# A change to a kernel

A Trainium2 kernel in raw Bass. Each change is traced through the code before it is run; then its result is given, and at the end why.

## The inputs

From the reference program:

~~~python
kernel_name = 'mk_adj_seq_d1_adj_r2_26f61b'
~~~

The reference program's inputs, by name, type and shape:

~~~text
x: float32 [4096, 256]
adj: int32 [4096, 4096]
L0_gnn_Wq: float32 [256, 256]
L0_gnn_bq: float32 [256]
L0_gnn_Wk: float32 [256, 256]
L0_gnn_bk: float32 [256]
L0_gnn_Wv: float32 [256, 256]
L0_gnn_bv: float32 [256]
L0_gnn_Wo: float32 [256, 256]
L0_gnn_bo: float32 [256]
L0_gnn_W1: float32 [1024, 256]
L0_gnn_b1: float32 [1024]
L0_gnn_W2: float32 [256, 1024]
L0_gnn_b2: float32 [256]
L0_gnn_ln1_g: float32 [256]
L0_gnn_ln1_b: float32 [256]
L0_gnn_ln2_g: float32 [256]
L0_gnn_ln2_b: float32 [256]
~~~

## The kernel

This version passes the check below. Parts that the changes do not touch are left out, as marked.

~~~python
from contextlib import ExitStack
import concourse.bass as bass
from concourse import mybir
ALU = mybir.AluOpType
ACT = mybir.ActivationFunctionType
F32 = mybir.dt.float32
I32 = mybir.dt.int32
U32 = mybir.dt.uint32
AX_X = mybir.AxisListType.X
P = 128
N = 4096
D = 256
# ... lines 13 to 16 left out
TILES = N // P
GROUP = 4
GROUPS = TILES // GROUP
KC = D // P
# ... lines 21 to 24 left out
BANK = 512
BANKS = 8
FOUND = 8
EDGES = [[0, 27, 94, 203, 353, 543, 774, 1047, 1360, 1713, 2108, 2544, 3020, 3537, N],
         [0, 448, 1792, N], [0, 448, 1792, N], [0, 1024, N]] + [[0, 1024, N]] * 4 + [[0, N]] * (TILES - 8)
ROOM = [16] + [8] * (TILES - 1)
CHUNKS = [1] + [2] * 7 + [3] * 4 + [2] * (TILES - 12)
NSEG = [len(e) - 1 for e in EDGES]
# ... lines 33 to 40 stand in the diff
        out.append(out[-1] + v)
    return out
KV_AT = [0, NCH[0], 0, NCH[2]] + [NCH[2] + NCH[3], NCH[0], 0, NCH[2]] * (TILES // GROUP - 1)
# ... lines 44 to 46 left out
class At:
# ... lines 48 to 50 left out
        self.g0 = g0 + j // GROUP
        self.rep = GROUP * self.g0 + self.j
        self.par = self.rep % 2
# ... lines 54 to 67 left out
    def next(self):
        return At(self.g, self.j + 1, self.g0)
def build(nc, x, xT, adj, wqkvT, bq, bk, bqkv, woT, bo, w1T, b1, w2T, b2, g1, be1, g2, be2, out):
    with ExitStack() as ctx:
        def sb(name, shape, dt=F32):
            return ctx.enter_context(nc.sbuf_tensor(name, shape, dt))
        def sem(name):
            return ctx.enter_context(nc.semaphore(name))
        def flat(ap):
            return ap.rearrange("p a b -> p (a b)")
        ps = ctx.enter_context(nc.psum_tensor("ps", [P, BANKS, BANK], F32))
        QE, SMALL, ELL, POST, ME, ACC = 0, 2, 3, 4, 6, 7
# ... lines 80 to 83 left out
        bias_qkv = sb("bias_qkv", [P, 3 * D])
# ... lines 85 to 87 left out
        rows = {n: sb("row_" + n, [P, D]) for n in ("bo", "b2", "g1", "be1", "g2", "be2")}
        ident = sb("ident", [P, P])
        not_ident = sb("not_ident", [P, P])
        before = sb("before", [P, P])
# ... lines 92 to 100 left out
        q_all = sb("q_all", [P, TILES, D])
        kv_dram = nc.dram_tensor("kv_table", (N, 2 * D), F32, kind="Internal").ap()
        kv_self = [sb(f"kv_self{i}", [P, 2 * D]) for i in range(2)]
        WORDS = FOUND + 2
        adj_buf = [sb(f"adj_buf{i}", [P, N + FOUND], I32) for i in range(2)]
# ... lines 106 to 124 left out
        kv_slots = sb("kv_slots", [P, NCH[0] + NCH[1], 2 * D])
# ... lines 126 to 137 left out
        s_const = sem("s_const")
# ... lines 139 to 144 left out
        s_qkv_ps = sem("s_qkv_ps")
        s_qkv_raw = sem("s_qkv_raw")
        s_qkv = sem("s_qkv")
        s_kv_out = [sem("s_kv_out0"), sem("s_kv_out1")]
# ... lines 149 to 164 left out
        onehot_ready = sem("onehot_ready")
# ... lines 166 to 182 left out
        acc_ps = sem("acc_ps")
        recip_ready = sem("recip_ready")
        ctx_ready = sem("ctx_ready")
# ... lines 186 to 193 stand in the diff
            "ffT": [P, FC, GROUP * P], "stats": [P, GROUP, 6], "mv": [P, GROUP, 2], "rstd": [P, GROUP], "spare": [P, 1],
        }
        x_h1 = sb("post_x_h1", [P, 2, GROUP, D])
# ... lines 197 to 204 stand in the diff
        lots = words + NCH[0] * P
        picked_of = [ff_flat[:, lots:lots + NCH[0] * ROOM[0]], picked[:]]
        absent_of = [ff_flat[:, lots + NCH[0] * ROOM[0]:lots + 2 * NCH[0] * ROOM[0]], absent[:]]
        onehot_of = [x_h1[:].rearrange("p a b c -> p (a b c)")[:, 0:NCH[0] * P].rearrange("p (c n) -> p c n", n=P),
                     onehot[0][:], onehot[1][:]]
        gKT = q_all[:].rearrange("p t d -> p (t d)").rearrange("p (k n) -> p k n", k=KC)
# ... lines 211 to 218 stand in the diff
        gV = g_small[:, KC * P + 8 * P:KC * P + 8 * P + TILES * DK].rearrange("p (t d) -> p t d", d=DK)
        gstat = sb("gstat", [P, 4])
        gpost = {"g": 1, **{n: (v[:, 0:1] if n in ("ctx", "x", "h1", "stats", "mv", "rstd") else v) for n, v in views.items()},
                 **post_signals("g_")}
        gpost["ctxT"] = post_buffers["ctxT"][:, :, 0:P]
        gpost["ffT"] = post_buffers["ffT"][:, :, 0:P]
# ... lines 225 to 229 left out
        CONSTS = 18
# ... lines 231 to 235 left out
        def wait(eng, s, value):
            if not isinstance(value, int) or value > 0:
                eng.wait_ge(s, value)
# ... lines 239 to 243 left out
        def lists(q, u):
            if q.rep == 0:
                return first_idx[:, u, :]
            at = unit_range(q) + u - NSEG[0]
            return flat(idx_all[:, bass.ds(at, 1), :]) if not isinstance(at, int) else idx_all[:, at, :]
        def kv(q):
# ... lines 250 to 262 stand in the diff
            for u in reversed(range(q.nseg)):
                lo, hi = cols[u], cols[u + 1]
                part = a[:, lo:hi + FOUND]
# ... lines 266 to 288 left out
        def count_act(act, q):
            act.wait_ge(diag_clear, q.t + 1)
            wait(act, counted, q.t)
            for u in range(q.nseg):
                lo, hi = EDGES[q.rep][u], EDGES[q.rep][u + 1]
                last = nc.scalar.activation(counted_out[:, lo:hi], adj_buf[q.par][:, lo:hi], ACT.Copy,
                                            accum_out=per_unit(counts, q, u))
            last.then_inc(counted, 1)
# ... lines 297 to 301 left out
        def starts_over(dve, g, g0):
            dve.wait_ge(counted, (g + 1) * GROUP)
            if g0 == 0:
                n0 = NSEG[0]
                nc.vector.tensor_scalar(over[:, 0:n0], counts[:, 0:n0], float(ROOM[0]), None, ALU.is_gt)
                n = U_AT[GROUP]
                nc.vector.tensor_scalar(over[:, n0:n], counts[:, n0:n], float(FOUND), None, ALU.is_gt).then_inc(over_ready, 1)
            else:
                c, n = units_of(counts, g, g0)
                nc.vector.tensor_scalar(units_of(over, g, g0)[0], c, float(FOUND), None, ALU.is_gt).then_inc(over_ready, 1)
        def starts_pe(pe, g, g0):
            c, n = units_of(counts, g, g0)
            pe.wait_ge(over_ready, g + 1)
            wait(pe, starts_ready, g)
            if isinstance(g, int):
                pe.wait_ge(counted, (g + 1) * GROUP)
            nc.tensor.matmul(ps[:, SMALL, 0:n], before[:], c, start=True, stop=True)
            nc.tensor.matmul(ps[:, SMALL, n:2 * n], all_ones[:], c, start=True, stop=True)
            nc.tensor.matmul(ps[:, SMALL, 2 * n:3 * n], all_ones[:], units_of(over, g, g0)[0], start=True, stop=True).then_inc(starts_ps, 1)
        def starts_dve(dve, g, g0):
# ... lines 322 to 324 left out
            nc.vector.tensor_scalar(mid, c, -0.5, 0.5, ALU.mult, ALU.add).then_inc(starts_link, 1)
# ... lines 326 to 335 left out
            else:
                there = bass.ds(at - NSEG[0], n) if not isinstance(at, int) else slice(at - NSEG[0], at - NSEG[0] + n)
                here = bass.ds(at, n) if not isinstance(at, int) else slice(at, at + n)
                nc.vector.tensor_copy(idx_all[:, there, FOUND], small[:, 0:n])
                nc.vector.tensor_tensor(bad[:, 0, here], small[:, n:2 * n], holds[:, here], ALU.is_gt)
# ... lines 341 to 348 stand in the diff
                last = nc.scalar.activation(flat(rt_of[buf(q)])[:, u * w:(u + 1) * w], edge_no[:, 0:w], ACT.Abs,
                                            bias=per_unit(neg_mid, q, u))
            last.then_inc(distance, 1)
        def rt_dve(dve, q):
            dve.wait_ge(distance, q.t + 1)
            for u in range(q.nseg):
                w = q.per * P
                part = flat(rt_of[buf(q)])[:, u * w:(u + 1) * w]
                last = nc.vector.tensor_scalar(part, part, per_unit(half, q, u), None, ALU.is_le)
            last.then_inc(rt_ready, 1)
        def lists_pe(pe, q, prefixes):
            pe.wait_ge(rt_ready, q.t + 1)
            pe.wait_ge(starts_ready, prefixes)
            wait(pe, onehot_ready, q.t)
            w = q.room + 2
            for c in range(q.nch):
                last = nc.tensor.matmul(ps[:, SMALL, c * w:(c + 1) * w], rt_of[buf(q)][:, c, :], lists(q, c // q.per),
                                        start=True, stop=True)
            last.then_inc(lists_ps, 1)
        def hot(q):
            return slot_hot[q.par][:, 0:q.nch * q.room].rearrange("p (c k) -> p c k", k=q.room)
        def cols_dve(dve, q):
            w = q.room + 2
            at = ps[:, SMALL, 0:q.nch * w].rearrange("p (c w) -> p c w", w=w)
            dve.wait_ge(lists_ps, q.t + 1)
            slots = slot_of[q.par][:, 0:q.nch]
            nc.vector.tensor_tensor(slots.rearrange("p (u c) -> p u c", c=q.per),
                                    edge_col[:, 0:q.per].unsqueeze(1).to_broadcast([P, q.nseg, q.per]),
                                    at[:, :, q.room].rearrange("p (u c) -> p u c", c=q.per), ALU.subtract).then_inc(slots_ready, 1)
            nc.vector.tensor_copy(row_of[q.par][:, 0:q.nch], at[:, :, q.room + 1])
            dve.wait_ge(slots_ready, q.t + 1)
            nc.vector.tensor_tensor(hot(q), slot_no[:, 0:q.room].unsqueeze(1).to_broadcast([P, q.nch, q.room]),
                                    slots.unsqueeze(2).to_broadcast([P, q.nch, q.room]), ALU.is_equal).then_inc(hot_ready, 1)
            dve.wait_ge(hot_ready, q.t + 1)
            wait(dve, cols_ready, q.t)
            pick = picked_of[1 if q.rep else 0][:, 0:q.nch * q.room].rearrange("p (c k) -> p c k", k=q.room)
            nc.vector.tensor_tensor(pick, hot(q), at[:, :, 0:q.room], ALU.mult).then_inc(picked_ready, 1)
            dve.wait_ge(picked_ready, q.t + 1)
            with nc.allow_low_precision(reason="one whole number below 4096 and zeros"):
                nc.vector.tensor_reduce(col_of[q.par][:, 0:q.nch], pick, AX_X, ALU.add).then_inc(cols_ready, 1)
        def onehot_dve(dve, q):
            wait(dve, acc_ps, q.t - 1)
            for c in range(q.nch):
                last = nc.vector.tensor_scalar(onehot_of[buf(q)][:, c, :], row_1[:], row_of[q.par][:, c:c + 1], None, ALU.is_equal)
            last.then_inc(onehot_ready, 1)
        def gather_pool(pool, q):
# ... lines 395 to 397 left out
            else:
                wait(pool, acc_ps, q.t - 3)
# ... lines 400 to 405 left out
        def self_load(act, q):
            wait(act, acc_ps, q.t - 1)
            rows_at = bass.ds(q.t * P, P) if not isinstance(q.t, int) else slice(q.t * P, (q.t + 1) * P)
# ... lines 409 to 422 left out
        def scores_dve(dve, q):
            dve.wait_ge(gathered[q.par], (q.total(G_AT) + q.nch) * 16)
            for bank, c0, n, place, number in fills(q):
                dve.wait_ge(qe_ps, number + 1)
                wait(dve, scores_ready, number if place == 0 else number - 1)
                nc.vector.tensor_tensor(product[place % 2][:, 0:n, :], ps[:, bank, 0:n * D].rearrange("p (c d) -> p c d", d=D),
                                        kv(q)[:, c0:c0 + n, 0:D], ALU.mult).then_inc(product_ready, 1)
                dve.wait_ge(product_ready, number + 1)
                if c0 == 0:
                    wait(dve, below_ready, q.t - 1)
                nc.vector.tensor_reduce(s_e[q.par][:, c0:c0 + n, :].rearrange("p c h -> p (c h)"),
                                        product[place % 2][:, 0:n, :].rearrange("p c (h d) -> p (c h) d", d=DK), AX_X, ALU.add
                                        ).then_inc(scores_ready, 1)
# ... lines 436 to 448 left out
        def ell_pe(pe, q):
# ... lines 450 to 452 left out
            for u in range(q.nseg):
                for c in range(q.per):
                    k = u * q.per + c
                    bank, off = ELL + u * w // BANK, u * w % BANK
# ... lines 457 to 517 left out
        def post_store(sp, q, n, t):
            sp.wait_ge(q["final"], n + 1)
            sp.dma_start(out_rows[:, bass.ds(t, q["g"]), :] if not isinstance(t, int) else out_rows[:, t:t + q["g"], :], q["h1"]
                         ).then_inc(q["stored"], 16)
# ... lines 522 to 531 left out
        def post_pe_attn(pe, q, n, bank):
# ... lines 533 to 537 left out
            last.then_inc(q["attn_ps"], 1)
        def post_pe_h1(pe, q, n, bank):
            pe.wait_ge(q["h1_done"], n + 1)
            transposed(pe, q["h1"], q["g"], bank, q["h1T_ps"])
        def post_pe_ff(pe, q, n, bank, fs):
            for f in fs:
                if f == 0:
                    pe.wait_ge(q["h1T"], n + 1)
                if f >= 2:
                    pe.wait_ge(q["ff"], n * FC + f - 1)
                for k in range(KC):
                    last = nc.tensor.matmul(ps[:, bank + f % 2, 0:q["g"] * P], w1[:, k, f * P:(f + 1) * P], q["ctxT"][:, k, :],
                                            start=(k == 0), stop=(k == KC - 1))
                last.then_inc(q["ff_ps"], 1)
        def post_pe_out(pe, q, n, bank, js):
            for j in js:
                if j == 0:
                    pe.wait_ge(q["ff"], (n + 1) * FC)
# ... lines 556 to 558 left out
                if j == q["g"] - 1:
                    last.then_inc(q["out_ps"], 1)
        def post_act_copy(act, q, n, bank, ready, done):
            w = KC * q["g"] * P
            act.wait_ge(q[ready], n + 1)
            src = flat(ps[:, bank:bank + (w + BANK - 1) // BANK, :])[:, 0:w]
            nc.scalar.copy(q["ctxT"], src.rearrange("p (k n) -> p k n", k=KC)).then_inc(q[done], 1)
        def post_act_ff(act, q, n, bank, fs):
            for f in fs:
                act.wait_ge(q["ff_ps"], n * FC + f + 1)
                nc.scalar.activation(q["ffT"][:, f, :], ps[:, bank + f % 2, 0:q["g"] * P], ACT.Relu,
                                     bias=bias_1T[:, f:f + 1]).then_inc(q["ff"], 1)
        def post_dve_sum(dve, q, n, bank, k):
# ... lines 572 to 574 left out
            ps_ready, other, add, res, mv_done = ((q["attn_ps"], q["x_biased"], q["x"], q["res1"], q["mv1"]) if k == 0 else
# ... lines 576 to 578 left out
            if k == 0:
                wait(dve, q["stored"], n * 16)
            nc.vector.tensor_tensor(flat(q["h1"]), src, flat(add), ALU.add).then_inc(res, 1)
            dve.wait_ge(res, n + 1)
            for j in range(g):
                last = nc.vector.bn_stats(q["stats"][:, j, :], q["h1"][:, j, :])
            last.then_inc(q["link"], 1)
            dve.wait_ge(q["link"], n * 2 + 1 + k)
            nc.vector.memset(q["spare"], 0.0)
            for j in range(g):
                last = nc.vector.bn_aggr(q["mv"][:, j, :], q["stats"][:, j, :])
# ... lines 590 to 599 stand in the diff
            pool.wait_ge(q["x_loaded"], (n + 1) * 16)
            nc.gpsimd.tensor_tensor(q["x"], q["x"], wide("bo", q["g"]), ALU.add).then_inc(q["x_biased"], 1)
        def post_pool_rstd(pool, q, n, k):
# ... lines 603 to 616 stand in the diff
        def general_sync(sp):
            with sp.Fori(0, GROUPS) as c:
                sp.wait_ge(s_gkt, c * KC)
                sp.dma_start(gXT, xT_cols[:, :, bass.ds(c * GROUP * P, GROUP * P)]).then_inc(s_gx, 16)
            with sp.Fori(0, TILES) as t:
                sp.wait_ge(s_gqt_ps, t)
                sp.dma_start(gx, xT_cols[:, :, bass.ds(t * P, P)]).then_inc(s_gxq, 16)
                sp.wait_ge(s_gmask, t)
                sp.dma_start(gadj, adj[bass.ds(t * P, P), :]).then_inc(s_gadj, 16)
                for h in range(HEADS):
                    sp.wait_ge(s_gpv, t * HEADS + h)
                    sp.dma_start(gV, kv_dram.rearrange("(t p) d -> p t d", p=P)[:, :, D + h * DK:D + (h + 1) * DK]).then_inc(s_gv, 16)
                post_load(sp, gpost, t, t)
                post_store(sp, gpost, t, t)
            sp.wait_ge(gpost["stored"], TILES * 16)
        def general_pool(pool):
# ... lines 633 to 642 stand in the diff
                    act.wait_ge(s_gkt_ps, c * KC + part + 1)
                    nc.scalar.activation(gKT[:, part, bass.ds(c * GROUP * P, GROUP * P)], ps[:, part, :], ACT.Identity,
                                         bias=bias_kT[:, part:part + 1]).then_inc(s_gkt, 1)
            with act.Fori(0, TILES) as t:
# ... lines 647 to 651 left out
                for h in range(HEADS):
# ... lines 653 to 656 left out
                    for part in range(PT_PARTS):
                        act.wait_ge(s_gpt_ps, n * PT_PARTS + part + 1)
                        nc.scalar.copy(gPT, flat(ps[:, 0:PT_TILES * P // BANK, :])).then_inc(s_gpt, 1)
# ... lines 660 to 662 left out
        def general_pe(pe):
            with pe.Fori(0, GROUPS) as c:
                pe.wait_ge(s_gx, (c + 1) * 16)
                pe.wait_ge(s_gkt, c * KC)
# ... lines 667 to 671 left out
            pe.wait_ge(s_gkt, GROUPS * KC)
            with pe.Fori(0, TILES) as t:
                pe.wait_ge(gpost["res2"], t)
# ... lines 675 to 708 left out
        def general_dve(dve):
            with dve.Fori(0, TILES) as t:
                dve.wait_ge(s_gadj, (t + 1) * 16)
                nc.vector.tensor_tensor(gadj[:, bass.ds(t * P, P)], gadj[:, bass.ds(t * P, P)], ident[:], ALU.add).then_inc(s_gdiag, 1)
                dve.wait_ge(s_gdiag, t + 1)
                nc.vector.tensor_scalar(gmask, gadj, 0.0, NEG, ALU.is_equal, ALU.mult).then_inc(s_gmask, 1)
                dve.wait_ge(s_gmask, t + 1)
                for h in range(HEADS):
                    n = t * HEADS + h
                    dve.wait_ge(s_gscores, n + 1)
                    nc.vector.tensor_tensor(gS, flat(ps[:]), gmask, ALU.add).then_inc(s_gmasked, 1)
# ... lines 720 to 722 left out
                    nc.vector.tensor_scalar(gstat[:, 1:2], gstat[:, 0:1], -SCALE, None, ALU.mult).then_inc(s_gnm, 1)
# ... lines 724 to 727 left out
                    nc.vector.tensor_scalar(gpost["ctx"][:, 0, h * DK:(h + 1) * DK], ps[:, BANKS - 1, 0:DK], gstat[:, 3:4], None,
                                            ALU.mult).then_inc(s_gctx, 1)
# ... lines 730 to 733 left out
        def general(eng, path):
            eng.wait_ge(flag_ready, 1)
            eng.wait_ge(post["stored"], GROUPS * 16)
            raised = eng.value_load(flag[0:1, 0:1], min_val=0, max_val=1)
            with eng.If(raised > 0):
# ... lines 739 to 748 stand in the diff
        def _(sp):
            def load_adj(q):
                wait(sp, extracted, q.t - 1)
                wait(sp, counted, q.t - 1)
                rows_at = bass.ds(q.t * P, P) if not isinstance(q.t, int) else slice(q.t * P, (q.t + 1) * P)
                sp.dma_start(adj_buf[q.par][:, 0:N], adj[rows_at, :]).then_inc(adj_loaded[q.par], 16)
            load_adj(At(0, 0, 0))
            for c in range(2):
                sp.dma_start(xbuf[:, c], xT_cols[:, :, c * GROUP * P:(c + 1) * GROUP * P]).then_inc(s_x[c], 16)
# ... lines 758 to 764 left out
        def _(pool):
            for t, v in ((ident, 0.0), (neg_half, -0.5), (eps_col, EPS), (not_ident, 1.0), (before, 1.0), (all_ones, 1.0),
                         (ones8, 1)):
                nc.gpsimd.memset(t[:], v).then_inc(s_const, 1)
            for b in adj_buf:
                nc.gpsimd.memset(b[:, N:N + FOUND], 1).then_inc(s_const, 1)
            pool.wait_ge(s_const, 9)
            diagonal = [[-1, P]]
            nc.gpsimd.affine_select(out=ident[:], in_=ident[:], compare_op=ALU.not_equal, fill=1.0, base=0,
                                    pattern=diagonal, channel_multiplier=1).then_inc(s_const, 1)
            nc.gpsimd.affine_select(out=not_ident[:], in_=not_ident[:], compare_op=ALU.not_equal, fill=0.0, base=0,
                                    pattern=diagonal, channel_multiplier=1).then_inc(s_const, 1)
            nc.gpsimd.affine_select(out=before[:], in_=before[:], compare_op=ALU.is_gt, fill=0.0, base=0,
                                    pattern=[[1, P]], channel_multiplier=-1).then_inc(s_const, 1)
            exact = {"allow_small_or_imprecise_dtypes": True}
            nc.gpsimd.iota(row_1[:], [[1, P]], base=1, channel_multiplier=0, **exact).then_inc(s_const, 1)
            nc.gpsimd.iota(edge_no[:], [[1, 3 * P]], base=0, channel_multiplier=0, **exact).then_inc(s_const, 1)
            nc.gpsimd.iota(edge_col[:], [[P, 3]], base=0, channel_multiplier=1, **exact).then_inc(s_const, 1)
            nc.gpsimd.iota(slot_no[:], [[1, max(ROOM)]], base=0, channel_multiplier=0, **exact).then_inc(s_const, 1)
            nc.gpsimd.iota(first_idx[:, :, ROOM[0] + 1], [[0, NSEG[0]]], base=1, channel_multiplier=1, **exact).then_inc(s_const, 1)
            nc.gpsimd.iota(idx_all[:, :, FOUND + 1], [[0, UNITS - NSEG[0]]], base=1, channel_multiplier=1, **exact).then_inc(s_const, 1)
            u = 0
            while u < UNITS:
                t = [i for i in range(TILES) if U_AT[i] <= u < U_AT[i + 1]][0]
                end = t
                while end < TILES and CHUNKS[end] == CHUNKS[t]:
                    end += 1
# ... lines 792 to 817 stand in the diff
                n = g - 1
                for j in range(GROUP):
                    q = At(g, j, g0)
                    if q.rep + 2 < TILES:
                        gather_pool(pool, q.next().next())
                    if j == 0 and g0 > 1:
# ... lines 824 to 847 stand in the diff
        def _(act):
            for dst, src in ((wqkv, wqkvT.rearrange("(k p) n -> p k n", p=P)), (bias_qkv, bqkv.to_broadcast([P, 3 * D]))):
                act.dma_start(dst[:], src).then_inc(s_first_weights, 16)
            count_act(act, At(0, 0, 0))
            for dst, src in ((wo, woT.rearrange("(k p) n -> p k n", p=P)),
                             (w1, w1T.rearrange("(k p) n -> p k n", p=P)), (w2, w2T.rearrange("(k p) n -> p k n", p=P)),
                             (bias_qT, bq), (bias_kT, bk), (bias_1T, b1)):
# ... lines 855 to 886 stand in the diff
                    q = At(g, j, g0)
# ... lines 888 to 906 stand in the diff
                        post_load(act, post, g, g * GROUP)
            loops(act, group)
            n = GROUPS - 1
            post_act_copy(act, post, n, POST, "ctxT_ps", "ctxT_done")
            post_act_copy(act, post, n, POST, "h1T_ps", "h1T")
            post_act_ff(act, post, n, POST, range(FC))
            general(act, general_act)
        @block.tensor
        def _(pe):
# ... lines 916 to 922 stand in the diff
                    for r in range(GROUP):
                        bank = 6 * (r % 2)
                        wait(pe, s_qkv_raw, (i * 2 + half_no) * GROUP + r - 1)
                        for at, cols in ((bank, slice(D, 3 * D)), (bank + 1, slice(0, D))):
                            for k in range(KC):
                                last = nc.tensor.matmul(ps[:, at, 0:cols.stop - cols.start], xbuf[:, half_no, k, r * P:(r + 1) * P],
# ... lines 929 to 945 stand in the diff
            def group(g, g0):
                n = g - 1
# ... lines 948 to 959 stand in the diff
                        post_pe_ctx(pe, post, n, POST, ctx_ready, g * GROUP)
# ... lines 961 to 972 stand in the diff
                        me_pe(pe, q.next())
                    if q.rep + 2 < TILES and FILLS[q.rep + 2] > 2:
# ... lines 975 to 986 stand in the diff
            post_pe_attn(pe, post, n, POST)
            post_pe_h1(pe, post, n, POST)
            post_pe_ff(pe, post, n, POST, range(FC))
            post_pe_out(pe, post, n, POST, range(GROUP))
            general(pe, general_pe)
        @block.vector
        def _(dve):
            dve.wait_ge(s_const, CONSTS)
            dve.wait_ge(s_holds, HOLDS)
# ... lines 996 to 1036 stand in the diff
                    if g0 > 1 and j == 0:
                        post_dve_sum(dve, post, n - 1, POST, 1)
                    if later and j == 1:
# ... lines 1040 to 1046 stand in the diff
                    if later and j == 1:
                        post_dve_norm(dve, post, n, 0)
# ... lines 1049 to 1057 stand in the diff
                    post_dve_sum(dve, post, n, POST, k)
                    post_dve_norm(dve, post, n, k)
            nc.vector.tensor_reduce(flag_f[:], flat(bad[:]), AX_X, ALU.max).then_inc(flag_link, 1)
# ... lines 1061 to 1094 left out
~~~

## The check

Each version is built for the chip and then run in the instruction-level simulator with its race detector on. The run must end, and the outputs must be finite and agree with the reference within bounds. A version can fail by a data race, a semaphore race, a deadlock, NaN or inf, wrong values, a read of memory that it has not written, or a refusal by the build. The simulator fills memory that was never written with NaN and refuses most reads of bytes that still belong to an earlier tile.

## Change 1, to the kernel above

~~~diff
--- before.py
+++ after.py
@@ -33,8 +33,9 @@
 NCH = [NSEG[t] * CHUNKS[t] for t in range(TILES)]
 FILLS = [(c + 1) // 2 for c in NCH]
 UNITS = sum(NSEG)
-AHEAD = 16
-LAG = 2
+AHEAD = 12
+LAG = 9
+COUNTING = GROUPS - AHEAD // GROUP
 def running(values):
     out = [0]
     for v in values:
@@ -186,8 +187,8 @@
         flag_link = sem("flag_link")
         flag_ready = sem("flag_ready")
         def post_signals(name):
-            signals = ("x_loaded x_biased ctxT_ps ctxT_done attn_ps res1 mv1 rstd1 norm1 h1_done h1T_ps h1T "
-                       "ff_ps ff h1_b2 out_ps res2 mv2 rstd2 norm2 final stored link plink").split()
+            signals = ("x_loaded x_biased ctxT_ps ctxT_done attn_ps res1 mv1 rstd1 norm h1_done h1T_ps h1T "
+                       "ff_ps ff h1_b2 out_ps res2 mv2 rstd2 final stored link plink").split()
             return {n: sem(name + n) for n in signals}
         post_shapes = {
             "ctx": [P, GROUP, D], "ctxT": [P, KC, GROUP * P], "x": [P, GROUP, D], "h1": [P, GROUP, D],
@@ -197,8 +198,8 @@
         post_buffers = {n: sb("post_" + n, s) for n, s in post_shapes.items() if n not in ("x", "h1")}
         views = {**{n: b[:] for n, b in post_buffers.items()}, "x": x_h1[:, 0], "h1": x_h1[:, 1]}
         post = {"g": GROUP, **views, **post_signals("p_")}
+        xbuf = flat(kv_slots[:, 12:16, :]).rearrange("p (b k n) -> p b k n", b=2, k=KC)
         ff_flat = flat(post_buffers["ffT"][:])
-        xbuf = ff_flat[:, 0:2 * KC * GROUP * P].rearrange("p (b k n) -> p b k n", b=2, k=KC)
         words = NCH[0] * ROOM[0] * HEADS
         spread_of = [ff_flat[:, 0:words], spread[:]]
         rt_of = [ff_flat[:, words:words + NCH[0] * P].rearrange("p (c n) -> p c n", n=P), rt[0][:], rt[1][:]]
@@ -211,8 +212,9 @@
         gmask = flat(kv_slots[:])[:, 0:N]
         gS = adj_buf[1][:, 0:N].bitcast(F32)
         gadj = adj_buf[0][:, 0:N]
-        gXT = xbuf[:, 0]
-        gx = xbuf[:, 1, :, 0:P]
+        g_xbuf = ff_flat[:, 0:2 * KC * GROUP * P].rearrange("p (b k n) -> p b k n", b=2, k=KC)
+        gXT = g_xbuf[:, 0]
+        gx = g_xbuf[:, 1, :, 0:P]
         g_small = flat(kv_slots[:])[:, N:]
         gQT = g_small[:, 0:KC * P].rearrange("p (k n) -> p k n", k=KC)
         gPT = g_small[:, KC * P:KC * P + 8 * P]
@@ -250,13 +252,15 @@
             return kv_slots[:, KV_AT[q.rep]:KV_AT[q.rep] + q.nch, :]
         def buf(q):
             return 0 if q.rep == 0 else 1 + q.par
-        def extract_dve(dve, q, n):
+        def clear_dve(dve, q):
             a = adj_buf[q.par]
-            cols = EDGES[q.rep]
             dve.wait_ge(adj_loaded[q.par], (q.g * 2 + q.j // 2 + 1) * 16)
             diag = a[:, bass.ds(q.t * P, P)] if not isinstance(q.t, int) else a[:, q.t * P:(q.t + 1) * P]
             wait(dve, extracted, q.t)
             nc.vector.tensor_tensor(diag, diag, not_ident[:], ALU.mult).then_inc(diag_clear, 1)
+        def extract_dve(dve, q, n):
+            a = adj_buf[q.par]
+            cols = EDGES[q.rep]
             dve.wait_ge(diag_clear, q.t + 1)
             if not isinstance(q.t, int):
                 nc.vector.memset(spare_dve[:, q.j:q.j + 1], 0.0)
@@ -341,8 +345,6 @@
                 nc.vector.tensor_copy(bad[:, 1, here], small[:, 2 * n:3 * n]).then_inc(starts_ready, 1)
         def distance_act(act, q):
             wait(act, me_ps, q.t - 1)
-            if q.rep == 0:
-                act.wait_ge(s_qkv_ps, TILES)
             act.wait_ge(starts_ready, q.g + 1)
             for u in range(q.nseg):
                 w = q.per * P
@@ -590,10 +592,16 @@
             last.then_inc(mv_done, 1)
         def post_dve_norm(dve, q, n, k):
             dve.wait_ge(q["rstd2" if k else "rstd1"], n + 1)
+            scale, shift = (rows["g2"], rows["be2"]) if k else (rows["g1"], rows["be1"])
             for j in range(q["g"]):
-                last = nc.vector.tensor_scalar(q["h1"][:, j, :], q["h1"][:, j, :], q["mv"][:, j, 0:1], q["rstd"][:, j:j + 1],
-                                               ALU.subtract, ALU.mult)
-            last.then_inc(q["norm2" if k else "norm1"], 1)
+                h = q["h1"][:, j, :]
+                last = nc.vector.scalar_tensor_tensor(h, h, q["mv"][:, j, 0:1], scale[:], ALU.subtract, ALU.mult)
+            last.then_inc(q["norm"], 1)
+            dve.wait_ge(q["norm"], n * 2 + 1 + k)
+            for j in range(q["g"]):
+                h = q["h1"][:, j, :]
+                last = nc.vector.scalar_tensor_tensor(h, h, q["rstd"][:, j:j + 1], shift[:], ALU.mult, ALU.add)
+            last.then_inc(q["final" if k else "h1_done"], 1)
         def wide(name, g):
             return rows[name][:].unsqueeze(1).to_broadcast([P, g, D])
         def post_pool_bias(pool, q, n):
@@ -603,14 +611,8 @@
             g = q["g"]
             pool.wait_ge(q["mv2" if k else "mv1"], n + 1)
             nc.gpsimd.tensor_tensor(q["rstd"], q["mv"][:, :, 1], eps_col[:, 0:g], ALU.add).then_inc(q["plink"], 1)
-            pool.wait_ge(q["plink"], n * 4 + 2 * k + 1)
+            pool.wait_ge(q["plink"], n * 2 + k + 1)
             nc.gpsimd.tensor_tensor(q["rstd"], q["rstd"], neg_half[:, 0:g], ALU.pow).then_inc(q["rstd2" if k else "rstd1"], 1)
-        def post_pool_affine(pool, q, n, k):
-            g = q["g"]
-            pool.wait_ge(q["norm2" if k else "norm1"], n + 1)
-            nc.gpsimd.tensor_tensor(q["h1"], q["h1"], wide("g2" if k else "g1", g), ALU.mult).then_inc(q["plink"], 1)
-            pool.wait_ge(q["plink"], n * 4 + 2 * k + 2)
-            nc.gpsimd.tensor_tensor(q["h1"], q["h1"], wide("be2" if k else "be1", g), ALU.add).then_inc(q["final" if k else "h1_done"], 1)
         def post_pool_b2(pool, q, n):
             pool.wait_ge(q["h1T_ps"], n + 1)
             nc.gpsimd.tensor_tensor(q["h1"], q["h1"], wide("b2", q["g"]), ALU.add).then_inc(q["h1_b2"], 1)
@@ -633,10 +635,8 @@
             with pool.Fori(0, TILES) as t:
                 post_pool_bias(pool, gpost, t)
                 post_pool_rstd(pool, gpost, t, 0)
-                post_pool_affine(pool, gpost, t, 0)
                 post_pool_b2(pool, gpost, t)
                 post_pool_rstd(pool, gpost, t, 1)
-                post_pool_affine(pool, gpost, t, 1)
         def general_act(act):
             with act.Fori(0, GROUPS) as c:
                 for part in range(KC):
@@ -739,10 +739,12 @@
                 path(eng)
             eng.wait_ge(flag_ready, 1)
         def loops(eng, group):
-            for g in range(4):
+            for g in range(3):
                 group(g, g)
-            with eng.Fori(4, GROUPS - 1) as g:
-                group(g, 4)
+            with eng.Fori(3, COUNTING) as g:
+                group(g, 3)
+            with eng.Fori(COUNTING, GROUPS - 1) as g:
+                group(g, COUNTING)
             group(GROUPS - 1, GROUPS - 1)
         block = ctx.enter_context(nc.Block())
         @block.sync
@@ -792,26 +794,29 @@
                 nc.gpsimd.memset(holds[:, u:U_AT[end]], float(CHUNKS[t] * P)).then_inc(s_holds, 1)
                 u = U_AT[end]
             pool.wait_ge(s_first_weights, 2 * 16)
-            def add_biases(t, par):
-                pool.wait_ge(s_qkv_raw, t + 1)
-                q_at = q_all[:, bass.ds(t, 1), :] if not isinstance(t, int) else q_all[:, t:t + 1, :]
-                nc.gpsimd.tensor_tensor(q_at, q_at, bias_qkv[:, 0:D].unsqueeze(1), ALU.add)
-                nc.gpsimd.tensor_tensor(kv_self[par][:], kv_self[par][:], bias_qkv[:, D:3 * D], ALU.add).then_inc(s_qkv, 1)
-                pool.wait_ge(s_qkv, t + 1)
-                rows_at = bass.ds(t * P, P) if not isinstance(t, int) else slice(t * P, (t + 1) * P)
-                pool.dma_start(kv_dram[rows_at, :], kv_self[par][:]).then_inc(s_kv_out[par], 16)
+            kv_groups = kv_dram.rearrange("(t p) d -> p t d", p=P)
             def project_pair(i, last):
                 for half_no in range(2):
+                    first = (i * 2 + half_no) * GROUP
                     for r in range(GROUP):
-                        add_biases((i * 2 + half_no) * GROUP + r, r % 2)
+                        t = first + r
+                        pool.wait_ge(s_qkv_raw, t + 1)
+                        q_at = q_all[:, bass.ds(t, 1), :] if not isinstance(t, int) else q_all[:, t:t + 1, :]
+                        nc.gpsimd.tensor_tensor(q_at, q_at, bias_qkv[:, 0:D].unsqueeze(1), ALU.add)
+                        kv_at = kv_slots[:, half_no * GROUP + r, :]
+                        nc.gpsimd.tensor_tensor(kv_at, kv_at, bias_qkv[:, D:3 * D], ALU.add).then_inc(s_qkv, 1)
                     if not last:
-                        cols = ((i + 1) * 2 + half_no) * GROUP * P
+                        cols = first * P + 2 * GROUP * P
                         pool.dma_start(xbuf[:, half_no], xT_cols[:, :, bass.ds(cols, GROUP * P)]).then_inc(s_x_later[half_no], 16)
+                    pool.wait_ge(s_qkv, first + GROUP)
+                    there = bass.ds(first, GROUP) if not isinstance(first, int) else slice(first, first + GROUP)
+                    pool.dma_start(kv_groups[:, there, :], kv_slots[:, half_no * GROUP:(half_no + 1) * GROUP, :]
+                                   ).then_inc(s_kv_out[half_no], 16)
             with pool.Fori(0, GROUPS // 2 - 1) as i:
                 project_pair(i, False)
             project_pair(GROUPS // 2 - 1, True)
-            for par in range(2):
-                pool.wait_ge(s_kv_out[par], TILES // 2 * 16)
+            for half_no in range(2):
+                pool.wait_ge(s_kv_out[half_no], GROUPS // 2 * 16)
             gather_pool(pool, At(0, 0, 0))
             gather_pool(pool, At(0, 1, 0))
             def group(g, g0):
@@ -824,24 +829,19 @@
                         post_pool_rstd(pool, post, n - 1, 1)
                     if j == 1 and g0 > 0:
                         post_pool_rstd(pool, post, n, 0)
-                    if j == 0 and g0 > 1:
-                        post_pool_affine(pool, post, n - 1, 1)
-                        post_store(pool, post, n - 1, (n - 1) * GROUP)
                     if j == 0 and g0 > 0:
                         post_pool_bias(pool, post, n)
-                    if j == 1 and g0 > 0:
-                        post_pool_affine(pool, post, n, 0)
+                    if j == 0 and g0 > 1:
+                        post_store(pool, post, n - 1, (n - 1) * GROUP)
                     if j == 2 and g0 > 0:
                         post_pool_b2(pool, post, n)
             loops(pool, group)
+            post_pool_bias(pool, post, GROUPS - 1)
             for n in (GROUPS - 2, GROUPS - 1):
                 if n == GROUPS - 1:
-                    post_pool_bias(pool, post, n)
                     post_pool_rstd(pool, post, n, 0)
-                    post_pool_affine(pool, post, n, 0)
                     post_pool_b2(pool, post, n)
                 post_pool_rstd(pool, post, n, 1)
-                post_pool_affine(pool, post, n, 1)
                 post_store(pool, post, n, n * GROUP)
             general(pool, general_pool)
         @block.scalar
@@ -855,32 +855,25 @@
                 act.dma_start(dst[:], src).then_inc(s_weights, 16)
             for name, src in (("bo", bo), ("b2", b2), ("g1", g1), ("be1", be1), ("g2", g2), ("be2", be2)):
                 act.dma_start(rows[name][:], src.to_broadcast([P, D])).then_inc(s_weights, 16)
-            def take(t, par, i):
+            def take(t):
+                c = t // GROUP
                 act.wait_ge(s_qkv_ps, t + 1)
-                wait(act, s_kv_out[par], i * 16)
-                nc.scalar.copy(kv_self[par][:], ps[:, 6 * par, :])
-                q_at = q_all[:, bass.ds(t, 1), :] if not isinstance(t, int) else q_all[:, t:t + 1, :]
-                nc.scalar.copy(q_at, ps[:, 6 * par + 1:6 * par + 2, 0:D]).then_inc(s_qkv_raw, 1)
-            for i in range(LAG):
-                take(2 * i, 0, i)
-                take(2 * i + 1, 1, i)
-            def take_and_count(g, g0):
-                for j in range(GROUP):
-                    i = g * GROUP + j + LAG
-                    if GROUP * g0 + j + LAG < TILES // 2:
-                        take(i * 2, 0, i)
-                        take(i * 2 + 1, 1, i)
-                    if GROUP * g0 + j > 0:
-                        count_act(act, At(g, j, g0))
-            take_and_count(0, 0)
-            take_and_count(1, 1)
-            take_and_count(2, 2)
-            take_and_count(3, 3)
-            for par in range(2):
-                act.wait_ge(s_kv_out[par], TILES // 2 * 16)
+                wait(act, s_kv_out[c % 2], c // 2 * 16)
+                bank = 6 * (t % 2)
+                nc.scalar.copy(kv_slots[:, t % (2 * GROUP), :], ps[:, bank, :])
+                nc.scalar.copy(q_all[:, t, :], ps[:, bank + 1, 0:D]).then_inc(s_qkv_raw, 1)
+            for t in range(TILES):
+                take(t)
+                i = (t - LAG) // 2 + 1
+                if t >= LAG and (t - LAG) % 2 == 0 and i < AHEAD:
+                    count_act(act, At(i // GROUP, i % GROUP, i // GROUP))
+                if t == 24:
+                    distance_act(act, At(0, 0, 0))
+                    distance_act(act, At(0, 1, 0))
+            for half_no in range(2):
+                act.wait_ge(s_kv_out[half_no], GROUPS // 2 * 16)
             self_load(act, At(0, 0, 0))
-            distance_act(act, At(0, 0, 0))
-            distance_act(act, At(0, 1, 0))
+            distance_act(act, At(0, 2, 0))
             def group(g, g0):
                 n = g - 1
                 for j in range(GROUP):
@@ -888,19 +881,25 @@
                     later = g0 > 0
                     if q.rep + 1 < TILES:
                         self_load(act, q.next())
-                    if q.rep + 2 < TILES:
-                        distance_act(act, q.next().next())
                     if later and j == 2:
-                        post_act_copy(act, post, n, POST, "h1T_ps", "h1T")
+                        post_act_ff(act, post, n, POST, range(0, 2))
                     if later and j == 3:
-                        post_act_ff(act, post, n, POST, range(6, 8))
+                        post_act_ff(act, post, n, POST, range(7, 8))
                     probs_act(act, q)
+                    if g0 < COUNTING and j != 2:
+                        count_act(act, At(g, j + AHEAD, g0))
                     if later and j == 0:
                         post_act_copy(act, post, n, POST, "ctxT_ps", "ctxT_done")
                     if later and j == 2:
-                        post_act_ff(act, post, n, POST, range(0, 6))
-                    if g0 < 4:
+                        post_act_ff(act, post, n, POST, range(2, 5))
+                    if q.rep + 3 < TILES:
+                        distance_act(act, q.next().next().next())
+                    if g0 < COUNTING and j == 2:
                         count_act(act, At(g, j + AHEAD, g0))
+                    if later and j == 1:
+                        post_act_copy(act, post, n, POST, "h1T_ps", "h1T")
+                    if later and j == 2:
+                        post_act_ff(act, post, n, POST, range(5, 7))
                     if j == 3:
                         wait(act, post["res1"], g)
                         act.wait_ge(acc_ps, 1)
@@ -916,7 +915,7 @@
             pe.wait_ge(s_first_weights, 2 * 16)
             def project(i):
                 for half_no in range(2):
-                    if isinstance(i, int):
+                    if isinstance(i, int) and i == 0:
                         pe.wait_ge(s_x[half_no], 16)
                     else:
                         pe.wait_ge(s_x_later[half_no], i * 16)
@@ -929,17 +928,20 @@
                                                         wqkv[:, k, cols], start=(k == 0), stop=(k == KC - 1))
                         last.then_inc(s_qkv_ps, 1)
             project(0)
-            with pe.Fori(1, GROUPS // 2) as i:
+            with pe.Fori(1, GROUPS // 2 - 1) as i:
                 project(i)
+            pe.wait_ge(s_const, CONSTS)
+            for g in range(2):
+                starts_pe(pe, g, g)
+            project(GROUPS // 2 - 1)
+            t0, t1 = At(0, 0, 0), At(0, 1, 0)
+            lists_pe(pe, t0, 2)
+            pe.wait_ge(onehot_ready, 1)
+            starts_pe(pe, 2, 2)
+            lists_pe(pe, t1, 3)
             pe.wait_ge(s_qkv, TILES)
             pe.wait_ge(s_weights, 16 * WEIGHT_DMAS)
-            pe.wait_ge(s_const, CONSTS)
-            for g in range(4):
-                starts_pe(pe, g, g)
-            t0, t1 = At(0, 0, 0), At(0, 1, 0)
-            lists_pe(pe, t0, 4)
             spread_queries_pe(pe, t0)
-            lists_pe(pe, t1, 4)
             ell_pe(pe, t0)
             me_pe(pe, t0)
             spread_queries_pe(pe, t1)
@@ -948,12 +950,12 @@
                 for j in range(GROUP):
                     q = At(g, j, g0)
                     later = g0 > 0
+                    if later and j == 2:
+                        post_pe_ff(pe, post, n, POST, range(0, 2))
+                    if later and j == 3:
+                        post_pe_ff(pe, post, n, POST, range(7, 8))
                     if q.rep + 2 < TILES:
-                        lists_pe(pe, q.next().next(), g + 4 if g0 < 4 else GROUPS)
-                    if later and j == 2:
-                        post_pe_h1(pe, post, n, POST)
-                    if later and j == 3:
-                        post_pe_ff(pe, post, n, POST, range(6, 8))
+                        lists_pe(pe, q.next().next(), g + 3 if g0 < COUNTING else GROUPS)
                     if q.rep + 1 < TILES:
                         ell_pe(pe, q.next())
                     if later and j == 0:
@@ -961,12 +963,12 @@
                     if q.rep + 2 < TILES and FILLS[q.rep + 2] <= 2:
                         spread_queries_pe(pe, q.next().next())
                     if later and j == 2:
-                        post_pe_ff(pe, post, n, POST, range(0, 3))
+                        post_pe_ff(pe, post, n, POST, range(2, 4))
                     if later and j == 3:
                         post_pe_out(pe, post, n, POST, range(0, 1))
                     sum_pe(pe, q)
                     if later and j == 2:
-                        post_pe_ff(pe, post, n, POST, range(3, 4))
+                        post_pe_ff(pe, post, n, POST, range(4, 5))
                     if later and j == 3:
                         post_pe_out(pe, post, n, POST, range(1, 2))
                     if q.rep + 1 < TILES:
@@ -975,12 +977,14 @@
                         spread_queries_pe(pe, q.next().next())
                     if later and j == 0:
                         post_pe_attn(pe, post, n, POST)
+                    if later and j == 1:
+                        post_pe_h1(pe, post, n, POST)
                     if later and j == 2:
-                        post_pe_ff(pe, post, n, POST, range(4, 6))
+                        post_pe_ff(pe, post, n, POST, range(5, 7))
                     if later and j == 3:
                         post_pe_out(pe, post, n, POST, range(2, 4))
-                if g0 < 4:
-                    starts_pe(pe, g + 4, g0 + 4)
+                if g0 < COUNTING:
+                    starts_pe(pe, g + 3, g0 + 3)
             loops(pe, group)
             n = GROUPS - 1
             post_pe_ctx(pe, post, n, POST, ctx_ready, TILES)
@@ -996,41 +1000,44 @@
             def extract(g, j, g0):
                 q = At(g, j, g0)
                 extract_dve(dve, q, q.total(HUNT_AT))
-            for g in range(2):
+            def search(g):
                 for j in range(GROUP):
+                    clear_dve(dve, At(g, j, g))
                     extract(g, j, g)
                 starts_over(dve, g, g)
-            with dve.Fori(2, 4) as g:
-                for j in range(GROUP):
-                    extract(g, j, 2)
-                starts_over(dve, g, 2)
-            for g in range(4):
-                starts_dve(dve, g, g)
+            search(0)
+            search(1)
+            starts_dve(dve, 0, 0)
+            starts_dve(dve, 1, 1)
             t0, t1 = At(0, 0, 0), At(0, 1, 0)
             rt_dve(dve, t0)
+            rt_dve(dve, t1)
+            search(2)
             cols_dve(dve, t0)
             onehot_dve(dve, t0)
-            rt_dve(dve, t1)
+            starts_dve(dve, 2, 2)
+            cols_dve(dve, t1)
+            onehot_dve(dve, t1)
             scores_dve(dve, t0)
             self_dve(dve, t0)
             spread_dve(dve, t0)
-            cols_dve(dve, t1)
             top_dve(dve, t0)
-            onehot_dve(dve, t1)
             def group(g, g0):
                 n = g - 1
                 for j in range(GROUP):
                     q = At(g, j, g0)
                     later = g0 > 0
                     q1, q2 = q.next(), q.next().next()
+                    if q1.rep < TILES:
+                        scores_dve(dve, q1)
                     if q2.rep < TILES:
                         rt_dve(dve, q2)
-                    if q1.rep < TILES:
-                        scores_dve(dve, q1)
                     below_dve(dve, q)
                     if q1.rep < TILES:
                         self_dve(dve, q1)
                         spread_dve(dve, q1)
+                    if g0 < COUNTING:
+                        clear_dve(dve, At(g, j + AHEAD, g0))
                     if q2.rep < TILES:
                         cols_dve(dve, q2)
                     weight_dve(dve, q)
@@ -1040,7 +1047,7 @@
                         post_dve_sum(dve, post, n, POST, 0)
                     if q1.rep < TILES:
                         top_dve(dve, q1)
-                    if g0 < 4:
+                    if g0 < COUNTING:
                         extract(g, j + AHEAD, g0)
                     if g0 > 1 and j == 0:
                         post_dve_norm(dve, post, n - 1, 1)
@@ -1049,9 +1056,9 @@
                     ctx_dve(dve, q)
                     if q2.rep < TILES:
                         onehot_dve(dve, q2)
-                if g0 < 4:
-                    starts_over(dve, g + 4, g0 + 4)
-                    starts_dve(dve, g + 4, g0 + 4)
+                if g0 < COUNTING:
+                    starts_over(dve, g + 3, g0 + 3)
+                    starts_dve(dve, g + 3, g0 + 3)
             loops(dve, group)
             for n in (GROUPS - 2, GROUPS - 1):
                 for k in ((1,) if n == GROUPS - 2 else (0, 1)):
~~~

### Trace

1. Hunks in diff order.
- Constants: `AHEAD = 12`, `LAG = 9`, new `COUNTING = 8 - 3 = 5`.
- Post signals: `norm1`/`norm2` become one `norm`.
- `xbuf` moves from `ff_flat` to `kv_slots` slots 12..15; `g_xbuf` keeps the old view for the general path.
- `extract_dve` is split into `clear_dve` (increments `diag_clear`) and `extract_dve`.
- `distance_act` loses its wait on `s_qkv_ps`.
- `post_dve_norm` now applies scale and shift too, on Vector with `scalar_tensor_tensor`; `post_pool_affine` is removed, and `plink` counts 2 per group.
- `loops`: groups 0..2 unrolled, Fori(3,5), Fori(5,7), then 7.
- Pool prologue: bias is added in `kv_slots` 0..7, with one kv store per four tiles.
- Pool group: affine calls removed, store and bias reordered.
- ACT prologue: 32 unrolled `take(t)` with counts interleaved, and two distances at `t == 24`. ACT group reordered.
- PE prologue: the last projection comes after `starts_pe` 0 and 1. PE group reordered.
- DVE prologue: `search(0)`, `search(1)`, two starts, two `rt_dve`, then `search(2)`. DVE group reordered.

2. `xbuf` size: NCH[0] = 14·1 and NCH[1] = 3·2, so `kv_slots` has 20 slots of 512 words. Slots 12..15 hold 2048 words, and the view needs 2·2·512 = 2048, so n = 512. It fits. The allocation itself does not grow.

3. Are kv slots 0..7 reused too early? `take(t)` for c = t//4 waits `s_kv_out[c % 2]` for `c // 2 * 16`. For t = 8, c = 2 and the wait is 16 on `s_kv_out[0]`, which is the full count of the first store of slots 0..3. The store waits `s_qkv >= first + GROUP` first. The Trainium skill states that only the full 16 means the data landed. Each parity has one store outstanding before its reuse, so this closes. The slots do not meet 12..15. The first gather writes slots 0..13 after both `s_kv_out` reach 64, which requires every projection to be read out. Closed.

4. `xbuf` reload: Pool issues it after `s_qkv_raw` covers the four tiles of that half, so the matmuls that read it are complete. PE waits `s_x_later[half_no] >= i * 16`. For i = 1, 2 and 3 the values are 16, 32 and 48, and pairs 0, 1 and 2 supply them. Closed.

5. Norm: `norm` receives n*2+1 after k = 0 and n*2+2 after k = 1, and the wait is `n * 2 + 1 + k`. It matches. `h`, `scale[:]` and `shift[:]` are [P, D] in SBUF starting at partition 0, and `mv`/`rstd` columns are [P, 1]. `plink` gets one increment per rstd call, and the wait n*2+k+1 matches. Both `final` and `h1_done` are incremented by the last Vector operation.

6. ACT prologue counts. The condition is `t >= LAG and (t - LAG) % 2 == 0 and i < AHEAD`, with `i = (t - LAG) // 2 + 1`. By hand:
- t = 9: i = 1.
- t = 11: i = 2.
- t = 13: i = 3.
- t = 15: i = 4.
- t = 17: i = 5.
- t = 19: i = 6.
- t = 21: i = 7.
- t = 23: i = 8.
- t = 25: i = 9.
- t = 29: i = 11.
- t = 31: i = 12, excluded.
Tile 0 is counted earlier. So tiles 0..11 are counted once each, which suits the later `j + AHEAD`. The number of counts is right; their position against other waits is still open.

7. Early part of the three-engine chain. PE runs `project(0)` and Fori(1,3), which is 24 projections. Each waits only on `s_qkv_raw` and the x loads. PE then enters `starts_pe(0)`, which waits `over_ready >= 1` and `counted >= 4`. Tile 3 is counted at t = 13, which needs `s_qkv_ps >= 14`, already available. `starts_pe(1)` needs `counted >= 8`. Tile 7 is counted at t = 21, which needs 22, also available. DVE `search(0)` and `search(1)` clear tiles 0..7, so `diag_clear` reaches 8, and `starts_dve(0)` and `starts_dve(1)` can finish. No cycle so far.

8. Next on ACT, at t = 23: `take(23)` needs `s_qkv_ps >= 24`, which is met, and the kv store of chunk 3, which is also met. Then `count_act(act, At(2, 0, 2))` runs. Its first line is `act.wait_ge(diag_clear, q.t + 1)`, and q.t is 8, so it needs 9. Which instruction raises `diag_clear` from 8 to 9? Only `clear_dve` for tile 8, the first call inside `search(2)`.

9. DVE order is `starts_dve(dve, 1, 1)`, `rt_dve(dve, t0)`, `rt_dve(dve, t1)`, `search(2)`. `rt_dve(t0)` begins with `dve.wait_ge(distance, q.t + 1)`, needing 1. `distance` is incremented only by `last.then_inc(distance, 1)` in `distance_act`. The first ACT call of that is under `if t == 24:`, one iteration after the count of tile 8. ACT waits at t = 23 for a Vector instruction that stands behind Vector's wait on an ACT instruction of t = 24. Both are program-order waits on in-order sequencers, so neither can pass.

10. Can anything else break the cycle? `distance_act(At(0,0,0))` appears nowhere before t = 24 on ACT, and no other engine issues it. `diag_clear` is incremented in `clear_dve` alone among the printed lines. The left-out lines 266 to 288 belong to `extract_dve` and other helpers; an extra increment of `diag_clear` there would have broken the tile numbering of every wait on it. `q.t` is the tile number, as `adj[rows_at, :]` with `q.t * P` shows. Had tile 8 been counted after the distances the ring would open, but at `LAG = 9` it is counted at 23. The cycle closes.

11. Remaining places, briefly. PE after `starts_pe(1)` runs `project(3)` and then `lists_pe(t0, 2)`, which waits on `rt_ready`; it hangs with the rest. In the loops, g = 3 and 4 count tiles 24..31 with reps 24..27, whose shapes are uniform, and `starts_pe(g + 3)` covers groups 3..7 once each. None of this is reached.

12. Weighing. The kv and `xbuf` moves, the norm rewrite and the loop split close. The prologue contains a certain cycle on every schedule: ACT `count_act` of tile 8 needs `diag_clear >= 9`, and DVE's `rt_dve(t0)` in front of that clear needs `distance >= 1`, which ACT issues only afterwards. No output is stored before this point. The forecast is a deadlock in the prologue.

Verdict before the run: it deadlocks (chance of passing: 3 in 100).

### Result

The version deadlocked.

~~~text
DeadlockException: Deadlock detected!
simulate(): machine quiescent with 57 timeline(s) still parked — deadlock:
  core 0 I-1093: parked on SemWait { wait: SyncWait { sync_type: semaphore, id: 115, ant_name: Some("diag_clear"), wait_mode: sem_ge_imm, wait_value: Some(9), wait_reg: None }, receive_overhead_ns: 4 }
  core 0 I-2170: parked on SemWait { wait: SyncWait { sync_type: semaphore, id: 109, ant_name: Some("s_qkv_raw"), wait_mode: sem_ge_imm, wait_value: Some(25), wait_reg: None }, receive_overhead_ns: 29 }
  core 0 I-391: parked on SemWait { wait: SyncWait { sync_type: semaphore, id: 109, ant_name: Some("s_qkv_raw"), wait_mode: sem_ge_imm, wait_value: Some(25), wait_reg: None }, receive_overhead_ns: 35 }
[cut]
~~~

## Trying a fix

Steps 8 and 9 found this fault: I-1093, parked on diag_clear at 9, is ACT's count of tile 8. A repair must put that count behind the distances of t == 24. LAG = 11 places it at t = 25 and still counts tile 11, at t = 31.

~~~diff
--- before.py
+++ after.py
@@ -35,5 +35,5 @@
 UNITS = sum(NSEG)
 AHEAD = 12
-LAG = 9
+LAG = 11
 COUNTING = GROUPS - AHEAD // GROUP
 def running(values):
~~~

Tiles 1 to 11 are counted at t = 11, 13, up to 31, each once. Tile 7 comes at t = 23, so starts_pe for group 1 completes before take(24) needs projection 24. The distances then free both rt_dve calls and the clear of tile 8 before the count at t = 25. The main risk is a second fault in the unreached loops, whose helpers are partly left out; their printed waits trace through without a cycle. Chance of passing: 88 in 100.

The patched version passed the check.

The run confirms that `LAG = 11` cures the cycle; the patched version was not run on a chip. It adds no wait, but each prologue count from tile 1 on now stands two takes later. "A repair must put that count behind the distances of t == 24" is too strong: VectorE could instead run `clear_dve` of tile 8 ahead of `rt_dve(dve, t0)`, which no run here tested.

## Why change 1 failed

The rule, from the code, is that a wait in program order holds everything that follows it on that engine. Before the change VectorE extracted all its early tiles before the first `rt_dve`, and ScalarE finished its early counts before the first `distance_act`, so neither order could turn back on the other. The same waits would hang a chip (not run).

The trace in hindsight. The forecast of a deadlock was right, and steps 8 and 9 decided it.

Step 6 is incomplete: its list goes from "t = 25: i = 9." to "t = 29: i = 11." and leaves out t = 27, i = 10; its total of tiles 0..11 still holds.

Step 11 is false in "PE after `starts_pe(1)` runs `project(3)` and then `lists_pe(t0, 2)`, which waits on `rt_ready`". The first three tiles of `project(3)` wait for `s_qkv_raw` of 23, 24 and 25, and only 24 increments arrive, so PE never reaches `lists_pe`.

Step 10 rested partly on left-out lines for other increments of `diag_clear`; the parked wait settles that doubt. The patched version passed, so no second fault that the check can see lay behind this one.

To carry over. When one engine's early work is interleaved with another's in a new prologue, write out both program orders and check, for each wait, that the increment it needs does not stand behind a wait on something this engine issues later. Follow the chain through a third engine where it passes one, and place each call at its exact iteration, above all where the index formula first asks for work that the other engine has moved behind a wait.
